# A change to a kernel

A Trainium2 kernel in raw Bass. Each change is traced through the code before it is run; then its result is given, and at the end why.

## The reference

~~~python
import numpy as np
import jax
import jax.numpy as jnp
def _softmax(x, axis=-1):
    return jax.nn.softmax(x, axis=axis)
def _gelu(x):
    return jax.nn.gelu(x, approximate=True)
def _silu(x):
    return jax.nn.silu(x)
def _sigmoid(x):
    return jax.nn.sigmoid(x)
def _layernorm(x, axis=-1, eps=1e-05):
    m = jnp.mean(x, axis=axis, keepdims=True)
    v = jnp.var(x, axis=axis, keepdims=True)
    return (x - m) / jnp.sqrt(v + eps)
def _scatter_add(tgt, idx, src, axis=0):
    return tgt.at[idx].add(src)
def _segment_sum(src, seg, n):
    return jax.ops.segment_sum(src, seg, n)
kernel_name = 'mk_sandwich_d1_jaxref_r4_e9ebc0'
def setup_inputs(seed: int=0):
    np.random.seed(seed)
    _w = jnp.asarray
    def _L0_attn_setup():
        import jax, jax.numpy as jnp
        import numpy as np
        B, S, HIDDEN = (2, 512, 1024)
        TP = 2
        PART = HIDDEN // TP
        NUM_HEADS = 16 // TP
        HEAD_DIM = PART // NUM_HEADS
        MASKED_BIAS = -10000.0
        key = jax.random.key(seed)
        k_x, k_wq, k_bq, k_wo, k_bo = jax.random.split(key, 5)
        x = jax.random.normal(k_x, (B, S, HIDDEN), dtype=jnp.float32)
        w_qkv = jax.random.normal(k_wq, (3 * PART, HIDDEN), dtype=jnp.float32) * 0.02
        b_qkv = jax.random.normal(k_bq, (3 * PART,), dtype=jnp.float32) * 0.02
        w_o = jax.random.normal(k_wo, (HIDDEN, PART), dtype=jnp.float32) * 0.02
        b_o = jax.random.normal(k_bo, (HIDDEN,), dtype=jnp.float32) * 0.02
        return {'x': x, 'w_qkv': w_qkv, 'b_qkv': b_qkv, 'w_o': w_o, 'b_o': b_o}
    _L0_attn_in = _L0_attn_setup()
    def _L0_ffn_setup():
        import jax, jax.numpy as jnp
        import numpy as np
        RANKS = (8, 16, 32, 64)
        TOPK = 1
        SCALING = 1.0 / 4
        key = jax.random.key(seed)
        ks = jax.random.split(key, 7)
        D_IN, D_OUT, MAX_R, N_RANKS = (1024, 1024, 64, len(RANKS))
        B_, S_ = (4, 512)
        return {'hidden_states': jax.random.normal(ks[0], (B_, S_, D_IN), jnp.float32), 'W': jax.random.normal(ks[1], (D_OUT, D_IN), jnp.float32) * 0.02, 'b': jax.random.normal(ks[2], (D_OUT,), jnp.float32) * 0.02, 'A': jax.random.normal(ks[3], (MAX_R, D_IN), jnp.float32) * 0.02, 'B': jnp.zeros((D_OUT, MAX_R), jnp.float32) + jax.random.normal(ks[4], (D_OUT, MAX_R), jnp.float32) * 0.02, 'gate_w': jax.random.normal(ks[5], (N_RANKS, D_IN), jnp.float32) * 0.02, 'gate_b': jax.random.normal(ks[6], (N_RANKS,), jnp.float32) * 0.02}
    _L0_ffn_in = _L0_ffn_setup()
    _d = {'L0_attn_x': _L0_attn_in['x'], 'L0_attn_w_qkv': _L0_attn_in['w_qkv'], 'L0_attn_b_qkv': _L0_attn_in['b_qkv'], 'L0_attn_w_o': _L0_attn_in['w_o'], 'L0_attn_b_o': _L0_attn_in['b_o'], 'L0_ffn_W': _L0_ffn_in['W'], 'L0_ffn_b': _L0_ffn_in['b'], 'L0_ffn_A': _L0_ffn_in['A'], 'L0_ffn_B': _L0_ffn_in['B'], 'L0_ffn_gate_w': _L0_ffn_in['gate_w'], 'L0_ffn_gate_b': _L0_ffn_in['gate_b']}
    _x0 = _d['L0_attn_x']
    _d['L0_attn_x'] = jax.random.normal(jax.random.fold_in(jax.random.key(seed), 1), (8, 512, 1024), dtype=_x0.dtype)
    del _x0
    return _d
def reference(L0_attn_x, L0_attn_w_qkv, L0_attn_b_qkv, L0_attn_w_o, L0_attn_b_o, L0_ffn_W, L0_ffn_b, L0_ffn_A, L0_ffn_B, L0_ffn_gate_w, L0_ffn_gate_b):
    def _L0_attn_ref(x, w_qkv, b_qkv, w_o, b_o):
        import jax, jax.numpy as jnp
        import numpy as np
        B, S, HIDDEN = (2, 512, 1024)
        TP = 2
        PART = HIDDEN // TP
        NUM_HEADS = 16 // TP
        HEAD_DIM = PART // NUM_HEADS
        MASKED_BIAS = -10000.0
        b, s, _ = x.shape
        qkv = x @ w_qkv.T + b_qkv
        q, k, v = jnp.split(qkv, 3, axis=-1)
        def to_heads(a):
            return a.reshape(b, s, NUM_HEADS, HEAD_DIM).transpose(0, 2, 1, 3)
        q, k, v = (to_heads(q), to_heads(k), to_heads(v))
        scores = jnp.einsum('bhfc,bhtc->bhft', k, q)
        causal = jnp.triu(jnp.ones((s, s), dtype=bool))
        scores = jnp.where(causal[None, None], scores, MASKED_BIAS)
        attn = jax.nn.softmax(scores, axis=-2)
        vals = jnp.einsum('bhft,bhfc->bhtc', attn, v)
        vals = vals.transpose(0, 2, 1, 3).reshape(b, s, PART)
        out = vals @ w_o.T + b_o
        return out
    def _L0_ffn_ref(hidden_states, W, b, A, B, gate_w, gate_b):
        import jax, jax.numpy as jnp
        import numpy as np
        RANKS = (8, 16, 32, 64)
        TOPK = 1
        SCALING = 1.0 / 4
        bsz, seq, d_in = hidden_states.shape
        out = jnp.einsum('bsd,od->bso', hidden_states, W) + b
        x = hidden_states.reshape(-1, d_in)
        scores = x @ gate_w.T + gate_b
        probs = jax.nn.softmax(scores, axis=-1)
        routing_weights, selected = jax.lax.top_k(probs, TOPK)
        routing_weights = routing_weights / jnp.sum(routing_weights, axis=-1, keepdims=True)
        lora_outputs = jnp.stack([x @ A[:r, :].T @ B[:, :r].T for r in RANKS], axis=1)
        sel = jnp.take_along_axis(lora_outputs, selected[:, :, None], axis=1)
        final = jnp.sum(sel * routing_weights[:, :, None], axis=1)
        return out + final.reshape(bsz, seq, -1)
    x = L0_attn_x
    x = x + _layernorm(_L0_attn_ref(_layernorm(x, axis=-1), L0_attn_w_qkv, L0_attn_b_qkv, L0_attn_w_o, L0_attn_b_o), axis=-1)
    x = x + _layernorm(_L0_ffn_ref(_layernorm(x, axis=-1), L0_ffn_W, L0_ffn_b, L0_ffn_A, L0_ffn_B, L0_ffn_gate_w, L0_ffn_gate_b), axis=-1)
    return x
_drawn_inputs = setup_inputs
def setup_inputs(seed=0):
    import zlib
    import numpy as np
    out = dict(_drawn_inputs(seed))
    spreads = {}
    factors = {'L0_ffn_b': 3.238, 'L0_ffn_gate_b': 22.242}
    for name, (base, spread) in spreads.items():
        noise = np.random.default_rng([zlib.crc32(name.encode()), seed]).standard_normal(out[name].shape)
        drawn = base * np.exp(spread * noise) if base else spread * noise
        out[name] = jnp.asarray(drawn.astype(out[name].dtype))
    for name, factor in factors.items():
        out[name] = (out[name] * factor).astype(out[name].dtype)
    return out
~~~

## The kernel

This version passes the check below. Parts that the changes do not touch are left out, as marked.

~~~python
from collections import namedtuple
from contextlib import ExitStack
import concourse.bass as bass
from concourse import mybir
ALU = mybir.AluOpType
ACT = mybir.ActivationFunctionType
AX = mybir.AxisListType
F32 = mybir.dt.float32
F32R = mybir.dt.float32r
U32 = mybir.dt.uint32
P = 128
EPS = 1e-5
MASKED = -10000.0
Programs = namedtuple("Programs", "sync gpsimd vector scalar tensor last_weights last_values", defaults=(None, None))
class Constants:
    def __init__(self, nc, ctx, NG, S):
        def sb(name, shape, dt):
            return ctx.enter_context(nc.sbuf_tensor(name, shape, dt))
        self.ident = sb("ident", [P, P], F32)
# ... lines 20 to 22 left out
        self.vt = sb("vt", [P, S], F32)
class Output:
    AHEAD = 4
    def __init__(self, nc, ctx, whole, S, D, PART, R, NAG):
        def sb(name, shape, dt, c=ctx):
            return c.enter_context(nc.sbuf_tensor(name, shape, dt))
        def sem(name):
            return whole.enter_context(nc.semaphore(name))
        KD, KV = D // P, PART // P
# ... lines 32 to 49 left out
        small = sb("small", [P, 2 * KD * (2 * PART + S) - used], F32)
# ... lines 51 to 56 left out
        self.floats = 2 * KV * D + 6 * PART + 2 * KD * (2 * PART + S) + 6 * D
# ... lines 58 to 94 left out
def attention_phase(nc, whole, x, wqkvT, bqk, bv, valsT, wl_late, vals_stored, ps_o, C, W, woT, bo, wagT, BT, gb):
    NB, S, D = x.shape
    E = wqkvT.shape[1]
    PART = E // 3
    HD = 64
    NH = PART // HD
    NPAIR = NH // 2
    KD = D // P
    NT = S // P
    assert NT == 4 and NH == 8 and S == 512
# ... lines 105 to 107 left out
    PT_BLOCKS = [(i, j, PT_OFF[j] + (i - j) * P) for j in range(NT) for i in range(j, NT)]
# ... lines 109 to 138 left out
    with ExitStack() as ctx:
        def sb(name, shape, dt, c=ctx):
            return c.enter_context(nc.sbuf_tensor(name, shape, dt))
        def sem(name):
            return whole.enter_context(nc.semaphore(name))
        wh_v = sb("wh_v", [P, KD, PART], F32R)
        wl_v = sb("wl_v", [P, KEPT, PART], F32R)
        with ExitStack() as shared:
            x3 = sb("x3", [P, 2, PART], F32, shared)
        wl_v_late = sb("wl_v_late", [P, KD - KEPT, PART], F32R)
        xs = sb("xs", [P, 3, D], F32)
        wh = sb("wh", [P, KD, 2 * PART], F32R)
        wl = sb("wl", [P, KD, 2 * PART], F32R)
        xTh = sb("xTh", [P, KD, S], F32R)
        xTl = sb("xTl", [P, KD, S], F32R)
        kst, qst = [], []
        for i in range(2):
            kst.append(sb(f"kst{i}", [P, 2, 2, S], F32R))
            qst.append(sb(f"qst{i}", [P, 2, S], F32R))
        RAW = 5
        with ExitStack() as early:
            raw = sb("raw", [P, RAW, 2 * PART], F32, early)
        v = sb("v", [P, NT, NH, 2 * HD], F32R)
# ... lines 162 to 169 left out
        stats = sb("stats", [P, NT, 12], F32)
        mv = sb("mv", [P, NT, 2], F32)
        var_eps = sb("var_eps", [P, NT], F32)
        rstd = sb("rstd", [P, NT], F32)
        nmean = sb("nmean", [P, NT], F32)
# ... lines 175 to 184 left out
        ps_s = ctx.enter_context(nc.psum_tensor("ps_s", [P, 3 * 512], F32))
        ps_j = [ps_o[:, i, :] for i in range(2)]
        ps_t = [ctx.enter_context(nc.psum_tensor(f"ps_t{i}", [P, 512], F32)) for i in range(2)]
        ps_v = ctx.enter_context(nc.psum_tensor("ps_v", [P, 512], F32))
        x_landed = [sem(f"x_landed{i}") for i in range(NT)]
# ... lines 190 to 192 left out
        w_hi = sem("w_hi")
# ... lines 194 to 205 left out
        x0_hi = sem("x0_hi")
# ... lines 207 to 212 left out
        x_lo_dve = sem("x_lo_dve")
        x_lo_pool = sem("x_lo_pool")
        wl_back = sem("wl_back")
        k_full = sem("k_full")
        k_high = sem("k_high")
        k_low = sem("k_low")
        q_full = sem("q_full")
# ... lines 220 to 238 left out
        vlo_done = sem("vlo_done")
        vals_ready = sem("vals_ready")
        next_landed = [sem(f"next_landed{n}") for n in range(len(W.chunks))]
        next_hi = sem("next_hi")
        next_lo, next_lo_pool = W.next_lo, W.next_lo_pool
        def blocks(first, *steps):
            whole_room = PT[:, :]
            return bass.AP(tensor=whole_room.tensor, offset=first * P,
                           ap=[whole_room.ap[0], *([step * P, count] for step, count in steps), [1, P]])
        HIGH_ROWS = [blocks(HIGH_AT[0], (1, 4)), blocks(0, (1, 4)), blocks(0, (HIGH_AT[2], 2), (W_STEP, 2)),
                     blocks(0, (W_STEP, 4))]
        LOW_ROWS = [PT[:, LOW_AT * P + PT_OFF[j]:LOW_AT * P + PT_OFF[j] + (NT - j) * P] for j in range(NT)]
        P32 = HIGH_AT[2] + W_STEP
        HIGH_GROUPS = [blocks(HIGH_AT[0], (1, 4)), blocks(HIGH_AT[1], (1, 4)), blocks(P32, (HIGH_AT[3] - P32, 2))]
        LOW_GROUPS = [PT[:, LOW_AT * P + o:LOW_AT * P + o + n] for o, n in PT_GROUP]
        W_SPREAD = blocks(0, (W_STEP, 3))
        W_DIAGONAL = PT[:, DIAGONAL_AT * P:(DIAGONAL_AT + 3) * P]
        xf = x.rearrange("b s d -> (b s) d")
        vf = valsT.rearrange("b c t -> (b c) t")
        ident, mhalf, eps, vt = C.ident, C.mhalf, C.eps, C.vt
        W_CHUNKS = [[k] for k in range(KD)] + [[k, k + 1] for k in range(0, KD, 2)]
        def wh_chunk(n):
            ks = W_CHUNKS[n]
            return wh[:, ks[0], :] if len(ks) == 1 else wh_v[:, ks[0]:ks[0] + 2, :]
        def wl_chunk(n):
            ks = W_CHUNKS[n]
            if len(ks) == 1:
                return wl[:, ks[0], :]
            return wl_v[:, ks[0]:ks[0] + 2, :] if ks[0] < KEPT else wl_v_late[:, :, :]
        def wl_values(k):
            return wl_v[:, k, :] if k < KEPT else wl_v_late[:, k - KEPT, :]
        def raw_chunk(n):
            return raw[:, n % RAW, :] if n < KD else raw[:, n % RAW, :].rearrange("p (k c) -> p k c", k=2)
        def x_half(t, b, g):
            cols = slice(g * PART, (g + 1) * PART)
            if t < 3:
                return xs[:, t, cols]
            return x3[:, g, :]
        def x_tile(t, b):
            if t < 3:
                return xs[:, t, :].rearrange("p (g c) -> p g c", g=2)
            return x3[:, :, :]
        def x_turned(t, b, g):
            return x_half(t, b, g).rearrange("p (k t) -> p k t", k=4)
# ... lines 283 to 289 stand in the diff
        def k_bank(p, b):
            return ps_t[0] if p == 1 and isinstance(b, int) and b == 0 else ps_j[0]
        def turned(h, place):
            half = TURNED.get(h, [None] * 3)[place]
            return [] if half is None else [half]
        def between(table, h, part, b):
            return [(kind, p, b + ahead, ks) for kind, p, ahead, ks in table[h][part]]
        def sync(sp):
            def load_x(t, b):
                sp.dma_start(x_tile(t, b), xf[bass.ds(b * S + t * P, P), :].rearrange("p (g c) -> p g c", g=2))\
                    .then_inc(x_landed[t], 16)
            def dup_k(p, b):
                sp.wait_ge(k_low, 4 * b + p + 1)
                sp.dma_start(kst[p % 2][HD:P, 0, :, :].bitcast(F32), kst[p % 2][0:HD, 0, :, :].bitcast(F32)).then_inc(k_dup[p % 2], 16)
                sp.dma_start(kst[p % 2][0:HD, 1, :, :].bitcast(F32), kst[p % 2][HD:P, 1, :, :].bitcast(F32)).then_inc(k_dup[p % 2], 16)
            def store_vals(h, b):
                sp.wait_ge(vals_ready, 1 + 8 * b + h + 1)
                sp.dma_start(vf[bass.ds(b * PART + h * HD, HD), :], vt[0:HD, :]).then_inc(vals_stored, 16)
            def load_next(n):
                what, k, raw_place, _, _ = W.chunks[n]
                if what == "B":
                    for half in range(2):
                        sp.dma_start(raw_place[half * W.R:(half + 1) * W.R, :], BT[:, :]).then_inc(next_landed[n], 16)
                else:
                    source = woT if what == "wo" else wagT
                    sp.dma_start(raw_place, source[k * P:(k + 1) * P, :]).then_inc(next_landed[n], 16)
            def load_vals(n):
                sp.dma_start(W.vraw[:, n % 2, :, :], vals_tile(valsT, 0, n)).then_inc(W.v_landed[n % 2], 16)
            def body(b):
                sp.wait_ge(k_full, 4 * b + 1)
                for t in range(3):
                    load_x(t, b + 1)
                for h in range(SLOTS):
                    if h == 2:
                        sp.wait_ge(v_full, 4 * b + 4)
                        load_x(3, b + 1)
                    if h in (3, 5):
                        dup_k((h + 1) // 2, b)
                    if h in (7, 9):
                        dup_k((h - 7) // 2, b + 1)
                    if h >= 2:
                        store_vals(h - 2, b)
                    if h == 6:
                        sp.wait_ge(k_full, 4 * b + 5)
                        sp.dma_start(wl_v_late[:, :, :].bitcast(F32), wl_late[:, :, :]).then_inc(wl_back, 16)
            def last_body(b):
# ... lines 336 to 350 left out
                sp.wait_ge(q_full, 4 * b + 4)
# ... lines 352 to 372 left out
            def load_w(n):
# ... lines 374 to 378 left out
                if len(ks) == 1:
                    source = wqkvT[ks[0] * P:(ks[0] + 1) * P, 0:2 * PART]
                else:
                    source = wqkvT[ks[0] * P:(ks[0] + 2) * P, 2 * PART:3 * PART].rearrange("(k p) c -> p k c", p=P)
# ... lines 383 to 399 left out
        def gpsimd(pool):
# ... lines 401 to 424 left out
            def diagonal(h, b):
# ... lines 426 to 428 left out
                pool.tensor_tensor(W_DIAGONAL.rearrange("p (i t) -> p i t", i=3),
                                   ident[:, :].unsqueeze(1).to_broadcast([P, 3, P]),
                                   wn[:, q, 0:3].unsqueeze(2).to_broadcast([P, 3, P]), ALU.mult).then_inc(d_ready, 1)
            def normalise(h, b):
                H, q = 8 * b + h, h % 2
                for i in range(NT):
# ... lines 435 to 437 left out
            def split_x(g, b, tiles):
                for t in tiles:
                    if g == 0 or t == 1:
                        pool.wait_ge(x_hi_act, 6 * b + 4 * g + t - 5)
                    else:
                        pool.wait_ge(q_full, 4 * b)
                        pool.wait_ge(x_raw, 8 * b - 6 + 2 * t)
                        pool.tensor_tensor(hold[:, 1 + t:2 + t], mone[0:1, :], mone[0:1, :], ALU.mult)
                        pool.tensor_scalar(x_place(xTh, t, g), x_turned(t, b, g), 1.0, 1.0, ALU.mult, ALU.mult)\
                            .then_inc(x_hi_pool, 1)
                        pool.wait_ge(x_hi_pool, 2 * b + t - 3)
                    pool.tensor_tensor(x_place(xTl, t, g), x_turned(t, b, g), x_place(xTh, t, g).bitcast(F32),
# ... lines 450 to 463 left out
            def next_low(n):
                _, _, raw_place, hi, lo = W.chunks[n]
# ... lines 466 to 475 left out
            def tile_residual(n):
                pool.wait_ge(W.x_landed[0], 16 * (n + 1))
                for half in range(2):
                    pool.wait_ge(W.z_done, 2 + 2 * n + half + 1)
                    cols = slice(PART * half, PART * half + PART)
                    pool.tensor_tensor(W.x1[n][:, cols], W.xs[0][:, cols], W.z[:, cols], ALU.add).then_inc(W.x1_done, 1)
            def last_body(b):
                turns = ((W.z_done, 2), (W.zf_done, 2), (W.out_done, 2), (W.x2_full, 2), (W.x1_done, 2),
                         (W.out_stored[0], 16), (W.out_stored[1], 16), (W.f_done, 3))
                for at, (done, turn) in enumerate(turns):
                    pool.memset(hold[:, 5 + at:6 + at], 0.0).then_inc(done, turn)
# ... lines 487 to 505 left out
            pool.memset(ident[:, :], 0.0).then_inc(consts, 1)
# ... lines 507 to 512 left out
            for i in range(NT):
                pool.memset(cnt[:, i:i + 1], float(S - (i + 1) * P)).then_inc(consts, 1)
# ... lines 515 to 522 left out
            pool.affine_select(out=ident[:, :], in_=ident[:, :], compare_op=ALU.not_equal, fill=1.0, base=0,
# ... lines 524 to 526 left out
            for t in range(NT):
                layernorm(t, 0)
            pool.wait_ge(w_hi, 1)
# ... lines 530 to 533 left out
        def vector(dve):
# ... lines 535 to 543 left out
            def x0_low(t):
                for g in range(2):
                    dve.wait_ge(x0_hi, 2 * t + g + 1)
                    dve.tensor_tensor(x_place(xTl, t, g), x0_bank(t, g)[:, :].rearrange("p (k t) -> p k t", k=4),
                                      x_place(xTh, t, g).bitcast(F32), ALU.subtract).then_inc(x_lo_dve, 1)
# ... lines 549 to 551 left out
            def x_low(g, b):
                for t in ((2, 3) if g == 0 else (0,)):
                    dve.wait_ge(x_hi_act, 6 * b + 4 * g + t - 5)
                    dve.tensor_tensor(x_place(xTl, t, g), x_turned(t, b, g), x_place(xTh, t, g).bitcast(F32),
                                      ALU.subtract).then_inc(x_lo_dve, 1)
            def p_lo(h, g, b):
                n = PT_GROUP[g][1] // P
                dve.wait_ge(t_hi, 3 * (8 * b + h) + g + 1)
                dve.tensor_tensor(LOW_GROUPS[g].rearrange("p (n c) -> p n c", n=n),
                                  ps_t[g % 2][:, 0:n * P].rearrange("p (n c) -> p n c", n=n),
                                  HIGH_GROUPS[g].bitcast(F32), ALU.subtract).then_inc(t_lo, 1)
            def q_lo(p, b):
                dve.wait_ge(q_high, 4 * b + p + 1)
                for s in range(2):
                    own, other = (slice(0, HD), slice(HD, P)) if s == 0 else (slice(HD, P), slice(0, HD))
                    last = dve.scalar_tensor_tensor(
                        out=qst[p % 2][other, s, :], in0=ps_j[1][own, :], scalar=bqk_s[own, p:p + 1],
# ... lines 569 to 579 left out
            def v_lo(t, b):
                dve.wait_ge(v_high, 4 * b + t + 1)
                dve.tensor_tensor(v[:, t, :, HD:2 * HD], ps_j[t % 2][:, :].rearrange("p (h c) -> p h c", h=NH),
                                  v[:, t, :, 0:HD].bitcast(F32), ALU.subtract).then_inc(v_low, 1)
            def scores_max(h, b):
# ... lines 585 to 589 left out
                diag = ps_s[:, 384:1536].rearrange("p (i c) -> p i c", c=384)[:, :, 0:P]
                dve.copy_predicated(diag, m.unsqueeze(1).to_broadcast([P, 3, P]),
                                    masked[:, :].unsqueeze(1).to_broadcast([P, 3, P])).then_inc(mask_done, 1)
                dve.copy_predicated(ps_s[:, 896:1024], m, masked[:, :].to_broadcast([P, P])).then_inc(mask_done, 1)
                dve.wait_ge(mask_done, 2 * H + 2)
                for i in range(NT):
                    last = dve.tensor_reduce(nm[:, q, i:i + 1], ps_s[:, S_OFF[i]:S_OFF[i] + (i + 1) * P],
# ... lines 597 to 603 left out
            def vals_sum(h, b):
# ... lines 605 to 607 left out
                dve.scalar_tensor_tensor(out=vt[0:HD, :], in0=ps_v[0:HD, :], scalar=bv_s[:, h:h + 1],
                                         in1=vt[HD:P, :], op0=ALU.add, op1=ALU.add).then_inc(vals_ready, 1)
            def next_low(n):
                _, _, raw_place, hi, lo = W.chunks[n]
# ... lines 612 to 617 left out
            def tile_out(n, half, statistics=True):
                cols = slice(PART * half, PART * half + PART)
# ... lines 620 to 622 left out
                dve.tensor_tensor(W.y[n][:, cols], ps_j[half][:, :], W.bo_s[:, cols], ALU.add).then_inc(W.y_done, 1)
# ... lines 624 to 630 left out
            def tile_statistics(n):
                for half in range(2):
                    dve.wait_ge(W.x1_done, 2 + 2 * n + half + 1)
                    dve.bn_stats(W.stats[1][:, 6 * half:6 * half + 6], W.x1[n][:, PART * half:PART * half + PART])
                dve.drain()
                dve.bn_aggr(W.mv[4], W.stats[1]).then_inc(W.mv_ready[1], 1)
            def product_statistics(n):
                for half in range(2):
                    dve.bn_stats(W.stats[0][:, 6 * half:6 * half + 6], W.y[n][:, PART * half:PART * half + PART])
                dve.drain()
                dve.bn_aggr(W.mv[n], W.stats[0]).then_inc(W.mv_ready[0], 1)
            def tile_low():
                for g in range(2):
                    dve.wait_ge(W.x2_hi, g + 1)
                    dve.tensor_tensor(W.x2Tl[0][:, 4 * g:4 * g + 4, :],
                                      ps_s[:, 512 * g:512 * g + 512].rearrange("p (k t) -> p k t", k=4),
                                      W.x2Th[0][:, 4 * g:4 * g + 4, :].bitcast(F32), ALU.subtract).then_inc(W.x2_lo, 1)
            def lows(h, part, b):
                for kind, p, row, ks in between(BETWEEN, h, part, b):
                    if ks is not FIRST:
                        {"q": q_lo, "k": k_lo, "v": v_lo}[kind](p, row)
# ... lines 652 to 767 left out
            def split_w(n):
                dve.wait_ge(w_hi, n + 1)
# ... lines 770 to 774 left out
            for t in range(NT):
# ... lines 776 to 789 left out
        def scalar(act):
# ... lines 791 to 795 left out
            def x0_high(t):
                for g in range(2):
                    act.wait_ge(x0_full, 2 * t + g + 1)
                    act.activation(x_place(xTh, t, g), x0_bank(t, g)[:, :].rearrange("p (k t) -> p k t", k=4), ACT.Copy)\
                        .then_inc(x0_hi, 1)
# ... lines 801 to 803 left out
            def x_high(g, b):
                if g == 0:
                    act.wait_ge(x_read, b)
                else:
                    act.wait_ge(q_full, 4 * b)
                for t in range(4 if g == 0 else 2):
                    act.wait_ge(x_raw, 8 * b - 7 + 2 * t + g)
                    act.activation(x_place(xTh, t, g), x_turned(t, b, g), ACT.Copy).then_inc(x_hi_act, 1)
            def p_hi(h, g, b):
                n = PT_GROUP[g][1] // P
                act.wait_ge(t_full[g % 2], 2 * (8 * b + h) + g // 2 + 1)
                act.activation(HIGH_GROUPS[g], ps_t[g % 2][:, 0:n * P].rearrange("p (n c) -> p n c", n=n), ACT.Copy)\
                    .then_inc(t_hi, 1)
            def masked_spread(h, b):
                act.wait_ge(t_full[1], 2 * (8 * b + h) + 2)
                act.activation(W_SPREAD, ps_t[1][:, 0:3 * P].rearrange("p (n c) -> p n c", n=3), ACT.Copy)\
                    .then_inc(wt_ready, 1)
            def q_hi(p, b):
                act.wait_ge(q_full, 4 * b + p + 1)
                for s in range(2):
                    own = slice(0, HD) if s == 0 else slice(HD, P)
                    last = act.activation(qst[p % 2][own, s, :], ps_j[1][own, :], ACT.Identity,
                                          bias=bqk_s[own, p:p + 1])
                last.then_inc(q_high, 1)
            def k_hi(p, b):
                act.wait_ge(k_full, 4 * b + p + 1)
# ... lines 830 to 834 left out
            def v_hi(t, b):
                act.wait_ge(v_full, 4 * b + t + 1)
                act.activation(v[:, t, :, 0:HD], ps_j[t % 2][:, :].rearrange("p (h c) -> p h c", h=NH), ACT.Copy)\
                    .then_inc(v_high, 1)
            def exps(h, b):
# ... lines 840 to 842 left out
                for i in range(NT):
                    n = (i + 1) * P
                    last = act.activation(pr[:, q, S_OFF[i]:S_OFF[i] + n], ps_s[:, S_OFF[i]:S_OFF[i] + n], ACT.Exp,
                                          bias=nm[:, q, i:i + 1], accum_out=acc[:, q, i:i + 1])
                last.then_inc(exp_done, 1)
            def vals_lo_part(h, b):
# ... lines 849 to 851 left out
                act.activation(vt[HD:P, :], ps_v[HD:P, :], ACT.Copy).then_inc(vlo_done, 1)
            def next_high(n):
                what, _, raw_place, hi, _ = W.chunks[n]
# ... lines 855 to 861 left out
            def tile_norm(out_, in_, c, row, done, n=0):
# ... lines 863 to 865 left out
                for half in range(2):
                    cols = slice(PART * half, PART * half + PART)
                    act.activation(out_[:, cols], in_[:, cols], ACT.Identity, scale=W.rstd[row], bias=W.shift[row])\
                        .then_inc(done, 1)
            def tile_high():
                for g in range(2):
                    act.wait_ge(W.x2_full, 2 + g + 1)
                    act.activation(W.x2Th[0][:, 4 * g:4 * g + 4, :],
                                   ps_s[:, 512 * g:512 * g + 512].rearrange("p (k t) -> p k t", k=4), ACT.Copy)\
                        .then_inc(W.x2_hi, 1)
            def highs(h, part, b):
                for kind, p, row, ks in between(BETWEEN, h, part, b):
                    if ks is not FIRST:
                        {"q": q_hi, "k": k_hi, "v": v_hi}[kind](p, row)
# ... lines 880 to 991 left out
            def split_w(n):
                act.wait_ge(w_landed[n % RAW], 16 * (n // RAW + 1))
                act.activation(wh_chunk(n), raw_chunk(n), ACT.Copy).then_inc(w_hi, 1)
            normalise_x0()
            x0_high(0)
            x0_high(1)
            split_w(0)
            x0_high(2)
            x0_high(3)
            for n in range(1, KD + 2):
                split_w(n)
            act.wait_ge(bias_landed, 32)
            act.wait_ge(consts, 15)
            k_hi(0, 0)
            q_hi(0, 0)
            for n in range(KD + 2, len(W_CHUNKS)):
                split_w(n)
            k_hi(1, 0)
            q_hi(1, 0)
            with act.Fori(0, NB - 1) as b:
                body(b)
            last_body(NB - 1)
        def values(pe, h, b):
            H = 8 * b + h
            pe.wait_ge(t_lo, 3 * H + 3)
            pe.wait_ge(wt_ready, 1 + H + 1)
            if h == 0:
                pe.wait_ge(v_low, 4 * b + 4)
            pe.wait_ge(vals_ready, 1 + H)
            for j in range(NT):
                pe.matmul(ps_v[:, :], v[:, j, h, :], HIGH_ROWS[j], start=(j == 0), stop=False, skip_group_check=True)
                last = pe.matmul(ps_v[:, j * P:], v[:, j, h, :], LOW_ROWS[j], start=False, stop=(j == NT - 1),
                                 skip_group_check=True)
            last.then_inc(pv_done, 1)
        def masked_weights(pe, h, b):
            H = 8 * b + h
            pe.wait_ge(d_ready, H + 1)
            pe.wait_ge(t_lo, 3 * H + 2)
            pe.matmul(ps_t[1][:, 0:3 * P], ones[:, 0:1].to_broadcast([P, P]), W_DIAGONAL,
                      start=True, stop=True).then_inc(t_full[1], 1)
        def last_weights(pe):
            masked_weights(pe, NH - 1, NB - 1)
        def last_values(pe):
            values(pe, NH - 1, NB - 1)
        def tensor(pe):
            def transpose_x0(t):
                if t > 0:
                    pe.wait_ge(xn_ready, t + 1)
# ... lines 1040 to 1047 stand in the diff
                    last.then_inc(x0_full, 1)
            def transpose_x(t, g, b):
                pe.wait_ge(xn_ready, 4 * b + t + 1)
                if (t, g) == (0, 0):
                    pe.wait_ge(v_low, 4 * b)
                elif (t, g) == (1, 0):
                    pe.wait_ge(k_low, 4 * b - 1)
                elif (t, g) == (2, 1):
                    pe.wait_ge(q_low, 4 * b - 1)
                else:
                    pe.wait_ge(x_raw, 8 * b - 8 + 2 * t + g)
                    if (t, g) == (2, 0):
                        pe.wait_ge(exp_done, 8 * b - 4)
                for k in range(4):
                    last = pe.transpose(x_bank(t, g)[:, k * P:(k + 1) * P], x_half(t, b, g)[:, k * P:(k + 1) * P],
                                        ident[:, :])
                last.then_inc(x_full, 1)
            def bank_free(kind, p, b, last):
                if kind == "k":
                    if p == 3 and not last:
                        pe.wait_ge(x_raw, 8 * b + 4)
                    elif p == 2:
                        pe.wait_ge(v_low, 4 * b + 3)
                    else:
                        pe.wait_ge(k_low, 4 * b + p)
                elif p == 2 and not last:
                    pe.wait_ge(x_raw, 8 * b + 2)
                elif p == 2:
                    pe.wait_ge(v_low, 4 * b + 4)
                elif p == 3 and not last:
                    pe.wait_ge(x_raw, 8 * b + 8)
                else:
                    pe.wait_ge(q_low, 4 * b + p)
            def project(kind, p, b, ks, last=False):
                ps = k_bank(p, b) if kind == "k" else ps_j[1]
                first = isinstance(b, int) and b == 0 and p < 2
                if 0 in ks and not (first and (kind, p) != ("q", 1)):
                    bank_free(kind, p, b, last)
                c = (kind == "k") * PART + p * P
                if (kind, p) == ("k", 0) and not first:
                    if ks[0] in (0, 4):
                        pe.wait_ge(x_hi_act, 6 * b - (2 if ks[0] == 0 else 0))
                    if ks[0] == 4:
                        pe.wait_ge(x_hi_pool, 2 * b)
                    for w, xT in ((wh, xTh), (wl, xTh), (wh, xTl)):
                        if xT is xTl and ks[0] in (0, 4):
                            pe.wait_ge(x_lo_dve, 8 + 3 * b - (1 if ks[0] == 0 else 0))
                            pe.wait_ge(x_lo_pool, 5 * b - (3 if ks[0] == 0 else 0))
                        for k in ks:
                            done = pe.matmul(ps[:, :], w[:, k, c:c + P], xT[:, k, :],
                                             start=(k == 0 and w is wh and xT is xTh),
                                             stop=(k == KD - 1 and xT is xTl), skip_group_check=True)
                else:
                    for k in ks:
                        for w, xT in ((wh, xTh), (wh, xTl), (wl, xTh)):
                            done = pe.matmul(ps[:, :], w[:, k, c:c + P], xT[:, k, :],
                                             start=(k == 0 and w is wh and xT is xTh), stop=(k == KD - 1 and w is wl),
                                             skip_group_check=True)
                if KD - 1 in ks:
# ... lines 1107 to 1116 stand in the diff
                elif t == 0:
                    pe.wait_ge(wl_back, 16 * b + 16)
                    pe.wait_ge(k_low, 4 * b + 2)
                elif t == 1:
                    pe.wait_ge(q_low, 4 * b + 2)
                else:
                    pe.wait_ge(v_low, 4 * b + t - 1)
                for k in ks:
                    w_high = wh_v[:, k, :]
                    for xT, w in ((xTh, w_high), (xTh, wl_values(k)), (xTl, w_high)):
                        done = pe.matmul(ps_j[t % 2][:, :], xT[:, k, t * P:(t + 1) * P], w,
                                         start=(k == 0 and xT is xTh and w is w_high), stop=(k == KD - 1 and xT is xTl))
                if KD - 1 in ks:
                    done.then_inc(v_full, 1)
            def scores(h, b, behind=False):
                H, p, s = 8 * b + h, h // 2, h % 2
                if h % 2 == 0:
                    pe.wait_ge(q_low, 4 * b + p + 1)
                    pe.wait_ge(k_dup[p % 2], 32 * (2 * b + p // 2 + 1))
                if h > 0:
                    pe.wait_ge(exp_done, H)
                if behind:
                    pe.wait_ge(x_raw, 8 * b + 5)
                for i in range(NT):
                    for part in range(2):
                        last = pe.matmul(ps_s[:, S_OFF[i]:S_OFF[i] + (i + 1) * P],
                                         qst[p % 2][:, s, i * P:(i + 1) * P],
                                         kst[p % 2][:, s, part, 0:(i + 1) * P],
                                         start=(part == 0), stop=(part == 1), skip_group_check=True)
                last.then_inc(s_done, 1)
            def transpose_p(h, g, b):
                H = 8 * b + h
                if g == 0:
                    pe.wait_ge(p_ready, H + 1)
                    if h > 0:
                        pe.wait_ge(t_lo, 3 * H)
                elif g == 1:
                    pe.wait_ge(wt_ready, 1 + H)
                else:
                    pe.wait_ge(t_lo, 3 * H + 1)
                o, n = PT_GROUP[g]
                for i, j, at in PT_BLOCKS:
                    if o <= at < o + n:
                        last = pe.transpose(ps_t[g % 2][:, at - o:at - o + P],
                                            pr[:, h % 2, S_OFF[i] + j * P:S_OFF[i] + (j + 1) * P], ident[:, :])
                last.then_inc(t_full[g % 2], 1)
            def tile_product(n, half, ks):
# ... lines 1164 to 1170 left out
                for k in ks:
                    for a, w in ((W.vh, W.woh), (W.vh, W.wol), (W.vl, W.woh)):
                        done = pe.matmul(ps_j[half][:, :], a[:, n % 2, k, :], w[:, k, PART * half:PART * half + PART],
                                         start=(k == 0 and a is W.vh and w is W.woh), stop=(k == W.KV - 1 and a is W.vl))
                if ks[-1] == W.KV - 1:
                    done.then_inc(W.o_full, 1)
            def transpose_tile():
                pe.wait_ge(exp_done, 8 * NB)
                for g in range(2):
                    pe.wait_ge(W.x2n_ready, g + 1)
                    for k in range(4):
                        done = pe.transpose(ps_s[:, 512 * g + k * P:512 * g + (k + 1) * P],
                                            W.x2n[:, (4 * g + k) * P:(4 * g + k + 1) * P], ident[:, :])
                    done.then_inc(W.x2_full, 1)
            def step(kind, p, row, ks, last):
                if kind == "v":
                    project_v(p, row, ks)
                else:
                    project(kind, p, row, ks, last)
            def steps(h, part, b, last=False):
                items = between(BETWEEN_LAST if last else BETWEEN, h, part, b)
                if part == 0 and h >= 2 and len(items) == 1:
                    kind, p, row, ks = items[0]
                    items = [(kind, p, row, ks[:len(ks) // 2]), (kind, p, row, ks[len(ks) // 2:])]
                for n, (kind, p, row, ks) in enumerate(items):
                    step(kind, p, row, ks, last)
# ... lines 1197 to 1208 left out
                    turns(h, 0, b)
                    if h >= 2:
                        values(pe, h - 2, b)
                    if 1 <= h <= NH:
                        transpose_p(h - 1, 0, b)
                        transpose_p(h - 1, 1, b)
                    turns(h, 1, b)
                    steps(h, 1, b)
                    turns(h, 2, b)
                    if h + 1 in AHEAD:
                        scores(h + 1, b)
                    if 1 <= h <= NH:
                        transpose_p(h - 1, 2, b)
            def last_body(b):
                whole, first, second = range(W.KV), range(W.KV // 2), range(W.KV // 2, W.KV)
                scores(0, b)
                for h in range(NH):
                    if h < 5:
                        steps(h, 0, b, True)
                    else:
                        tile_product(h - 5, 1, first)
                        masked_weights(pe, h - 2, b)
                        tile_product(h - 5, 1, second)
                    if h >= 2:
                        values(pe, h - 2, b)
                    if h >= 1:
                        transpose_p(h - 1, 0, b)
                        transpose_p(h - 1, 1, b)
                    if h < 4:
                        steps(h, 1, b, True)
                    else:
                        tile_product(h - 4, 0, whole)
                    if h + 1 < NH:
                        scores(h + 1, b)
                    if h >= 1:
                        transpose_p(h - 1, 2, b)
                tile_product(3, 1, whole[:1])
                masked_weights(pe, NH - 2, b)
                tile_product(3, 1, whole[1:3])
                values(pe, NH - 2, b)
                transpose_tile()
                transpose_p(NH - 1, 0, b)
                transpose_p(NH - 1, 1, b)
# ... lines 1252 to 1273 stand in the diff
            with pe.Fori(0, NB - 1) as b:
                body(b)
            last_body(NB - 1)
        return Programs(sync, gpsimd, vector, scalar, tensor, last_weights, last_values)
def output_phase(nc, whole, x, valsT, vals_stored, ps_o, C, W, bf, out):
    NB, S, D = x.shape
    PART = valsT.shape[1]
    R = W.R
    RANKS = (8, 16, 32, 64)
    NG = len(RANKS)
    NAG = W.wagh.shape[2]
    GW = NAG // 3
    assert 3 * GW == NAG and GW <= 512 and 2 * GW < D
    U0 = D - 2 * GW
    G0 = U0 + R
    BANK_COLS = [(0, GW), (GW, 2 * GW), (2 * GW, D)]
    BANK_ORDER = (2, 0, 1)
    KD = D // P
    KV = PART // P
    H = 512
    LAST_PIECES = [(0, H), (H, H + H // 2), (H + H // 2, D)]
    with ExitStack() as ctx:
        def sb(name, shape, dt, c=ctx):
            return c.enter_context(nc.sbuf_tensor(name, shape, dt))
        def sem(name):
            return whole.enter_context(nc.semaphore(name))
        sb("weights_room", [P, W.floats], F32)
        wagh, wagl, woh, wol, Bh, Bl = W.wagh, W.wagl, W.woh, W.wol, W.Bh, W.Bl
        vraw, vh, vl, bo_s, z, x2n = W.vraw, W.vh, W.vl, W.bo_s, W.z, W.x2n
        stats, mv, var_eps, rstd, shift = W.stats, W.mv, W.var_eps, W.rstd, W.shift
        ident, mhalf, eps, keep = C.ident, C.mhalf, C.eps, C.keep
        y = [sb("y4", [P, D], F32), *W.y[1:], sb("y3", [P, D], F32)]
        xs = W.xs + [sb("xt1", [P, D], F32)]
        x1 = W.x1 + [sb(f"x1_{i}", [P, D], F32) for i in range(2, 4)]
        x2Th = W.x2Th + [sb("x2Th1", [P, KD, P], F32R)]
        x2Tl = W.x2Tl + [sb("x2Tl1", [P, KD, P], F32R)]
        bf_s = sb("bf_s", [P, D], F32)
        gb_s = W.gb_s
        scores = sb("scores", [P, NG], F32)
        pmax = sb("pmax", [P, 2], F32)
        tmax = sb("tmax", [P, 2], F32)
        bank_stats = sb("bank_stats", [P, 18], F32)
        um = sb("um", [P, R], F32)
# ... lines 1317 to 1341 left out
        def sync(sp):
            def load_v(b, i):
                sp.dma_start(vraw[:, i % 2, :, :], vals_tile(valsT, b, i)).then_inc(v_landed[i % 2], 16)
            def load_x(b, i):
                sp.dma_start(xs[(i + 1) % 2][:, :], xf[bass.ds(b * S + i * P, P), :])\
                    .then_inc(x_landed[(i + 1) % 2], 16)
            def body(b, left):
                for i in range(4):
# ... lines 1350 to 1355 left out
                    if i + 1 < left:
                        sp.wait_ge(out_done, 2 + 2 * (4 * b + i + 1))
                        sp.dma_start(outf[bass.ds(b * S + i * P, P), :], x1[i % 4][:, :]).then_inc(out_stored[i % 2], 16)
                        continue
                    for piece, (lo, hi) in enumerate(LAST_PIECES):
                        sp.wait_ge(out_done, 2 + 2 * (4 * b + i) + piece + 1)
                        sp.dma_start(outf[bass.ds(b * S + i * P, P), lo:hi], x1[i % 4][:, lo:hi])\
# ... lines 1363 to 1589 left out
        def tensor(pe, last_weights, last_values):
            def attention_product(b, i):
                n = 4 * b + i
                pe.wait_ge(v_ready, n + 1)
                for half in range(2):
                    pe.wait_ge(y_done, 2 * n - 1 + half)
                    cols = slice(H * half, H * half + H)
                    for k in range(KV):
                        for a, w in ((vh, woh), (vh, wol), (vl, woh)):
                            last = pe.matmul(ps_o[:, half, :], a[:, i % 2, k, :], w[:, k, cols],
                                             start=(k == 0 and a is vh and w is woh), stop=(k == KV - 1 and a is vl))
                    last.then_inc(o_full, 1)
            def transpose_x2(n):
                for g in range(2):
                    pe.wait_ge(x2n_ready, 2 * n + g + 1)
                    pe.wait_ge(x2_lo, 2 * n - 1 + g)
                    for k in range(4):
                        last = pe.transpose(ps_x[:, g, k * P:(k + 1) * P], x2n[:, (4 * g + k) * P:(4 * g + k + 1) * P],
                                            ident[:, :])
                    last.then_inc(x2_full, 1)
            LOW_READY = {4: 1, 5: 2, 6: 3}
            def low_rank(banks):
                for g in banks:
                    lo, hi = BANK_COLS[g]
                    for Bp in (Bh, Bl):
                        last = pe.matmul(ps_f[:, g, 0:hi - lo], uT[:, :], Bp[:, lo:hi], start=False,
                                         stop=(Bp is Bl), skip_group_check=True)
                    last.then_inc(f_full, 1)
            def ffn(b, i, last_tiles, first=False):
# ... lines 1619 to 1622 left out
                for m, g in enumerate(BANK_ORDER):
                    cols = slice(GW * g, GW * g + GW)
                    pe.wait_ge(f_done, 3 * n + m + 1)
                    for k in range(KD):
# ... lines 1627 to 1630 left out
                        for a, w in ((xh, wagh), (xh, wagl), (xl, wagh)):
                            last = pe.matmul(ps_f[:, g, 0:GW], a[:, k, :], w[:, k, cols],
                                             start=(k == 0 and a is xh and w is wagh), stop=False,
                                             skip_group_check=True)
                        if first and g == 2 and k == 1:
                            last_weights(pe)
                        if first and g == 2 and k == KD // 2:
                            last_values(pe)
                        if g == 1 and k == (0 if last_tiles else KD - 3):
                            pe.wait_ge(us_ready, n + 1)
                            pe.transpose(ps_u[:, 0:P], us[:, :], ident[:, :]).then_inc(ut_full, 1)
# ... lines 1642 to 1656 left out
            def body(b, last, first=False):
                for i in range(4):
                    ffn(b, i, last, first and i == 0)
# ... lines 1660 to 1666 left out
def build(nc, valsT, wl_late, out, x, wqkvT, bqk, bv, woT, bo, wagT, bf, gb, BT):
    with ExitStack() as whole:
        C = Constants(nc, whole, gb.shape[0], x.shape[1])
# ... lines 1670 to 1672 left out
        ps_o = whole.enter_context(nc.psum_tensor("ps_o", [P, 2, 512], F32))
        attention = attention_phase(nc, whole, x, wqkvT, bqk, bv, valsT, wl_late, vals_stored, ps_o, C, W, woT, bo, wagT, BT,
                                    gb)
        output = output_phase(nc, whole, x, valsT, vals_stored, ps_o, C, W, bf, out)
        block = whole.enter_context(nc.Block())
        @block.sync
        def _(sp):
# ... lines 1680 to 1682 left out
        def _(pool):
# ... lines 1684 to 1686 left out
        def _(dve):
# ... lines 1688 to 1690 left out
        def _(act):
# ... lines 1692 to 1694 left out
        def _(pe):
            attention.tensor(pe)
            output.tensor(pe, attention.last_weights, attention.last_values)
def kernel(L0_attn_x, L0_attn_w_qkv, L0_attn_b_qkv, L0_attn_w_o, L0_attn_b_o, L0_ffn_W, L0_ffn_b, L0_ffn_A,
# ... lines 1699 to 1719 left out
    aps = {k: nc.dram_tensor(f"in_{k}", a.shape, mybir.dt.from_np(a.dtype), kind="ExternalInput").ap()
           for k, a in arrays.items()}
    valsT = nc.dram_tensor("valsT", (x.shape[0], part, x.shape[1]), F32, kind="Internal").ap()
    wl_late = nc.dram_tensor("wl_late", (P, 2, part), F32, kind="Internal").ap()
    out = nc.dram_tensor("out", x.shape, F32, kind="ExternalOutput").ap()
# ... lines 1725 to 1727 left out
~~~

## The check

Each version is built for the chip and then run in the instruction-level simulator with its race detector on. The run must end, and the outputs must be finite and agree with the reference within bounds. A version can fail by a data race, a semaphore race, a deadlock, NaN or inf, wrong values, a read of memory that it has not written, or a refusal by the build. The simulator fills memory that was never written with NaN and refuses most reads of bytes that still belong to an earlier tile.

## Change 1, to the kernel above

~~~diff
--- before.py
+++ after.py
@@ -283,7 +283,9 @@
         def x_place(xT, t, g):
             return xT[:, 4 * g:4 * g + 4, t * P:(t + 1) * P]
         def x0_bank(t, g):
-            return (ps_t if t % 2 else ps_j)[g]
+            if t == 1:
+                return ps_v if g else ps_s[:, 1024:1536]
+            return ps_t[g] if t == 2 else ps_s[:, 512 * g:512 * g + 512]
         X_BANK = {(0, 0): 1, (0, 1): 1, (1, 0): 0, (1, 1): 0, (2, 1): 1, (3, 0): 1, (3, 1): 1}
         def x_bank(t, g):
             return ps_s[:, 0:512] if (t, g) == (2, 0) else ps_j[X_BANK[t, g]]
@@ -1040,8 +1042,8 @@
                 for g in range(2):
                     if t == 0:
                         pe.wait_ge(x0_first, g + 1)
-                    if t >= 2:
-                        pe.wait_ge(x_lo_dve, 2 * t + g - 3)
+                    if t == 3:
+                        pe.wait_ge(x_lo_dve, g + 1)
                     for k in range(4):
                         last = pe.transpose(x0_bank(t, g)[:, k * P:(k + 1) * P], x_half(t, 0, g)[:, k * P:(k + 1) * P],
                                             ident[:, :])
@@ -1107,10 +1109,14 @@
                     done.then_inc(k_full if kind == "k" else q_full, 1)
                 elif KD // 2 - 1 in ks and (kind, p) == ("q", 3):
                     done.then_inc(x_read, 1)
-            def first_chunk(w, xT):
-                for c, ps in ((PART, ps_j[0]), (0, ps_j[1])):
-                    pe.matmul(ps[:, :], w[:, 0, c:c + P], xT[:, 0, :], start=(w is wh and xT is xTh), stop=False,
-                              skip_group_check=True)
+            def chunk(k, w, xT, first=0, last=S):
+                for kind, ps in (("k", ps_j[0]), ("q", ps_j[1])):
+                    c = (kind == "k") * PART
+                    done = pe.matmul(ps[:, first:last], w[:, k, c:c + P], xT[:, k, first:last],
+                                     start=(k == first == 0 and w is wh and xT is xTh),
+                                     stop=(k == KD - 1 and w is wl), skip_group_check=True)
+                    if k == KD - 1 and w is wl:
+                        done.then_inc(k_full if kind == "k" else q_full, 1)
             def project_v(t, b, ks):
                 if 0 not in ks:
                     pass
@@ -1252,22 +1258,28 @@
                 tile_product(3, 1, whole[3:])
                 transpose_p(NH - 1, 2, b)
             pe.wait_ge(consts, 15)
-            for t in range(NT):
+            for t in range(NT - 1):
                 transpose_x0(t)
-            for _ in range(12):
-                pe.transpose(ps_s[:, 0:P], ident[:, :], ident[:, :])
-            pe.wait_ge(x_lo_dve, 2 * NT - 2)
+            pe.wait_ge(x0_hi, 4)
+            pe.wait_ge(w_hi, 1)
+            chunk(0, wh, xTh, 0, 2 * P)
+            pe.wait_ge(x_lo_dve, 4)
+            chunk(0, wh, xTl, 0, 2 * P)
+            transpose_x0(NT - 1)
+            for _ in range(8):
+                pe.transpose(ps_v[:, 0:P], ident[:, :], ident[:, :])
             pe.wait_ge(x0_hi, 2 * NT)
-            pe.wait_ge(w_hi, 1)
-            first_chunk(wh, xTh)
+            chunk(0, wh, xTh, 2 * P, S)
             pe.wait_ge(w0_lo, 1)
-            first_chunk(wl, xTh)
+            chunk(0, wl, xTh)
             pe.wait_ge(x_lo_dve, 2 * NT)
-            first_chunk(wh, xTl)
+            chunk(0, wh, xTl, 2 * P, S)
             for k in range(1, KD):
+                pe.wait_ge(w_hi, k + 1)
+                chunk(k, wh, xTh)
+                chunk(k, wh, xTl)
                 pe.wait_ge(w_ready, k)
-                for kind in ("k", "q"):
-                    project(kind, 0, 0, range(k, k + 1))
+                chunk(k, wl, xTh)
             project("k", 1, 0, WHOLE)
             project("q", 1, 0, WHOLE)
             pe.wait_ge(w_ready, len(W_CHUNKS) - 1)
~~~

### Trace

**Step 1, the hunks in order.**
- `x0_bank`: tile 0 goes to `ps_s` columns 0:512 and 512:1024. Tile 1 goes to `ps_s` 1024:1536 and `ps_v`, tile 2 to `ps_t[0]` and `ps_t[1]`, and tile 3 to `ps_s` 0:512 and 512:1024 again. `ps_j` is no longer used.
- `transpose_x0`: the `x_lo_dve` wait remains only for t == 3, at g + 1.
- `first_chunk` becomes `chunk(k, w, xT, first, last)`: it takes column ranges, has its own start and stop, and increments `k_full` and `q_full`.
- Tensor prologue: three tiles are transposed, then come half-width products of chunk 0, tile 3, and 8 filler transposes into `ps_v`. The remaining halves follow, then k = 1..7 with waits on `w_hi` and `w_ready`.

**Step 2, operands.** `ps_s[:, 1024:1536]` is an AP. It is sliced again with `[:, :]` and `[:, k * P:(k + 1) * P]`, and the `ps_j[i]` APs were sliced the same way. PSUM holds `ps_o` 2 banks, `ps_s` 3, `ps_t` 2 and `ps_v` 1, which is 8 in all. Each 512-column float32 piece of `ps_s` is 2 KiB, one bank, so every x0 target is a single bank. The default `last=S` is bound in the enclosing function.

**Step 3, does tile 3 overwrite data not yet read?** Tile 0, g sits in `ps_s` bank g. ACT reads it and increments `x0_hi`. DVE waits `x0_hi >= 2 * t + g + 1`, reads it and increments `x_lo_dve`. The count g + 1 is therefore the DVE read of tile 0, half g, and it comes after ACT's read of the same bank. The wait `x_lo_dve >= g + 1` covers both readers. The tensor queue has also passed `pe.wait_ge(x_lo_dve, 4)` by then.

**Step 4, tiles 0 to 2 without waits.** Their seven banks in use (`ps_s` 0, 1, 2, `ps_v`, `ps_t` 0, 1) are distinct, counting six writes: t0 two, t1 two, t2 two. While ACT reads bank 0 the transposes write other banks. DVE reads (t, g) only after ACT has finished that half, and ACT goes on to another bank. "Seven" above is corrected to six; no bank repeats before tile 3. No printed line of another engine touches them earlier.

**Step 5, first half-width products.** `chunk(0, wh, xTh, 0, 2 * P)` reads `xTh[:, 0, 0:256]`, written by `x0_high(0)` and `x0_high(1)`. Those are ACT counts 1 to 4, and `x0_hi >= 4` orders them. `w_hi >= 1` orders `wh[:, 0, :]`. ACT may be writing tile 2 at columns 256:384 meanwhile, bytes disjoint from 0:256 of row k = 0. `chunk(0, wh, xTl, 0, 2 * P)` follows `x_lo_dve >= 4`, which is both halves of tiles 0 and 1. Both write `ps_j`, which no x0 reader uses now.

**Step 6, written bits.** `start=(k == first == 0 and ...)` is true only for k = 0, first = 0, `wh`, `xTh`: once per bank. The Trainium skill's PSUM page says this clears the bits of the whole 2 KiB bank, in the quadrants written, then sets only its own columns, 0:256. The next product adds on 0:256. `chunk(0, wh, xTh, 2 * P, S)` has first = 256, so start is False; on columns 256:512 the bits are clear and it overwrites. `chunk(0, wl, xTh)` adds over all 512, and `chunk(0, wh, xTl, 2 * P, S)` adds on 256:512. Each half thus receives its three terms once. The transposes in between go to other banks and cannot clear these bits. Uninitialised NaN is overwritten rather than added to.

**Step 7, the filler.** `pe.transpose(ps_v[:, 0:P], ...)` hits the bank of tile 1, g = 1. Would ACT or DVE still be reading it? That half is `x0_hi` count 4 and `x_lo_dve` count 4, and both have been waited for by this queue. Nothing reads the filler, and `values` restarts the bank with `start=(j == 0)`. The Trainium skill says matmuls complete in program order, so the two writes are ordered.

**Step 8, the remaining halves.** `x0_hi >= 8` precedes the second `xTh` product and `w0_lo >= 1` precedes `wl`, as before. `x_lo_dve >= 8` precedes `xTl` at 256:512. For k = 1..7 no tile is still being split.

**Step 9, the weight loop.** For k = 1, `w_hi >= 2`: ACT alone increments it in the printed lines, in the order n = 0, 1, ..., so count 2 means `wh[:, 1, :]` is written. For k = 4 it is 5 and for k = 7 it is 8. Before the `wl` product the wait is `w_ready >= k`, the threshold the removed `project` calls used for the same chunk. Who increments `w_ready` is in omitted lines, but the meaning is unchanged. At k = 7, `chunk(k, wl, xTh)` is the last call; stop is true and each bank's matmul increments `k_full` and `q_full` once. Chunks with `w is wh` do not increment. Counts are 1 and 1, as `k_hi(0, 0)` and `q_hi(0, 0)` require.

**Step 10, terms per k.** `wh·xTh`, `wh·xTl` and `wl·xTh` each occur once for k and q columns. `c` is PART for k and 0 for q, matching `project` with p = 0.

**Step 11, can it lock?** Tile 3 now stands behind `x0_hi >= 4`, `w_hi >= 1` and `x_lo_dve >= 4`. ACT's order is `x0_high(0)`, `x0_high(1)`, `split_w(0)`, `x0_high(2)`, so the first two counts need only tiles 0 and 1 and the landing of weight chunk 0. The old tile 3, g = 1 already waited for `x_lo_dve >= 2*3+1-3 = 4`, so DVE's hidden order can supply 4 before tile 3. `split_w(0)` has no printed dependence on tile 3; lines 374 to 378 of `load_w` are left out. For k ≤ 7, `w_hi >= 8` is met by ACT's loop to n = 9, before it stops at `k_hi(0, 0)`.

**Step 12, later users of the moved banks.** `project("k", 1, 0, WHOLE)` writes `ps_t[0]` with no bank wait. Its last readers are tile 2's, `x_lo_dve` count 5, covered by the wait for 8. `scores(0, 0)` writes all of `ps_s`; tile 3's readers are counts 7 and 8 and tile 1's is 3. `project("q", 1, ...)` still waits `q_low >= 1` through `bank_free`.

**Step 13, reuse of x storage.** `x3` shares room with `wl_v_late`, and tile 3 is now transposed later. The late weight chunk is n = 11 if KEPT is 6, as the two-row `wl_late` implies. ACT splits it only after `k_hi(0, 0)`, hence after `k_full`, which follows tile 3's transposes. The sync queue reloads `xs` after `k_full >= 1`, equally late.

**Step 14, weighing.** No fault is found. The riskiest new access is the unstarted write of columns 256:512 of `ps_j`, closed by the bank-wide clear of the single start. Next is the filler on `ps_v`, closed by `pe.wait_ge(x_lo_dve, 4)`. What doubt remains lies in the omitted loading and DVE prologue lines. The forecast is that the version passes.

Verdict before the run: it passes the check (chance of passing: 90 in 100).

### Result

The version passed the check. It also gave the right result on a Trainium2 chip.

## Why change 1 passed

A near version gave wrong values:

~~~text
output 0 (8, 512, 1024): relative error 7.760e-02 (under 2e-2 is asked for); farthest at (0, 68, 193): 1.4196860790252686 for -2.8546934127807617
~~~

From that version to this one:

~~~diff
--- before.py
+++ after.py
@@ -1114,6 +1114,6 @@
                     c = (kind == "k") * PART
                     done = pe.matmul(ps[:, first:last], w[:, k, c:c + P], xT[:, k, first:last],
-                                     start=(k == 0 and w is wh and xT is xTh), stop=(k == KD - 1 and w is wl),
-                                     skip_group_check=True)
+                                     start=(k == first == 0 and w is wh and xT is xTh),
+                                     stop=(k == KD - 1 and w is wl), skip_group_check=True)
                     if k == KD - 1 and w is wl:
                         done.then_inc(k_full if kind == "k" else q_full, 1)
~~~

The riskiest place is the split of chunk 0 into column halves of one PSUM bank. `chunk(0, wh, xTh, 0, 2 * P)` opens each `ps_j` bank with start true, and `chunk(0, wh, xTl, 0, 2 * P)` adds to columns 0:256. Later `chunk(0, wh, xTh, 2 * P, S)` writes 256:512. The line that keeps this right is `start=(k == first == 0 and w is wh and xT is xTh)`: with first = 256 it is false.

The deciding rule is in the Trainium skill's PSUM page: a first matmul clears the written bits of the whole 2 KiB bank in the quadrants it writes, and leaves the data. A matmul without it adds where the bit is set and overwrites where it is clear. So columns 256:512 are still overwritten, while 0:256 keep their bits.

The near version tested only `k == 0`, so the second half also started. Its clear reached 0:256, and `chunk(0, wl, xTh)` then replaced the sum there. For k and q of pair 0 in batch 0, chunk 0's `wh`·`xTh` and `wh`·`xTl` terms were lost in tokens 0 to 255. The message fits: finite values, relative error 7.760e-02, farthest at (0, 68, 193), in batch 0 and token 68. It names no instruction, but this expression is the only difference between the versions.

The trace in hindsight. Step 6 decided it: one start per bank, and clear bits on 256:512 make the later write an overwrite. Step 12 has one false statement: "`scores(0, 0)` writes all of `ps_s`". The blocks are 128 + 256 + 384 + 512 = 1280 columns out of 1536. Its ordering conclusion needs only the waits it names. Step 4's "seven" was corrected there to six.

Steps 9, 11 and 13 rested partly on left-out lines: the increments of `w_ready`, the weight loads, DVE's prologue order, and the value of KEPT. The simulator pass settles these doubts for the checker; the chip run gave the right result too.

To carry over. When one accumulation is split into column ranges of a single PSUM bank, and one range still has terms to be added when the next one begins, check that only the first matmul into that bank carries start, and follow the written bits of each range through every later matmul.
